# A change to a kernel

A Trainium2 kernel in Tile. Each change is traced through the code before it is run; then its result is given, and at the end why.

## The inputs

From the reference program:

~~~python
kernel_name = 'mk_perceiver_d1_seqx_r2_7116a6'
~~~

The reference program's inputs, by name, type and shape:

~~~text
x: float32 [1, 512, 512]
ctx_1024: float32 [1, 8192, 512]
L0_xattn_gamma_x: float32 [512]
L0_xattn_beta_x: float32 [512]
L0_xattn_gamma_l: float32 [512]
L0_xattn_beta_l: float32 [512]
L0_xattn_Wq: float32 [512, 512]
L0_xattn_Wkv: float32 [512, 1024]
L0_xattn_Wo: float32 [512, 512]
L0_attn_Wq: float32 [8, 512, 512]
L0_attn_bq: float32 [8, 512]
L0_attn_Wk: float32 [8, 512, 512]
L0_attn_bk: float32 [8, 512]
L0_attn_Wv: float32 [8, 512, 512]
L0_attn_bv: float32 [8, 512]
L0_attn_Wo: float32 [8, 512, 512]
L0_attn_bo: float32 [8, 512]
L0_attn_ln1_s: float32 [8, 512]
L0_attn_ln1_b: float32 [8, 512]
L0_attn_Wf1: float32 [8, 512, 2048]
L0_attn_bf1: float32 [8, 2048]
L0_attn_Wf2: float32 [8, 2048, 512]
L0_attn_bf2: float32 [8, 512]
L0_attn_ln2_s: float32 [8, 512]
L0_attn_ln2_b: float32 [8, 512]
L0_ffn_controller: float32 [512, 16, 4]
L0_ffn_f1: float32 [512, 16, 4, 64]
L0_ffn_f2: float32 [16, 4, 64, 512]
L0_ffn_bias: float32 [16, 4, 64]
~~~

## The kernel

This version passes the check below. Parts that the changes do not touch are left out, as marked.

~~~python
from contextlib import ExitStack, nullcontext
import concourse.bass as bass
import concourse.tile as tile
from concourse import mybir
from concourse._compat import with_exitstack
from concourse.masks import make_identity
F32 = mybir.dt.float32
I32 = mybir.dt.int32
AF = mybir.ActivationFunctionType
ALU = mybir.AluOpType
AX = mybir.AxisListType
PSUM = bass.MemoryType.PSUM
DRAM = bass.MemoryType.DRAM
P = 128
D = 512
DC = D // P
T = 512
TT = T // P
CTX = 8192
BLK = 512
NBLK = CTX // BLK
SPT = 4
NT = NBLK // SPT
NCHUNK = (CTX + T) // P
HD = 64
NPAIR = 4
NL = 8
DFF = 2048
NF = DFF // P
GS = 16
NG = T // GS
NES = 64
SCALE = HD**-0.5
C_GX, C_BX, C_GL, C_BL = 0, 4, 8, 12
C_BQ, C_BK, C_BV = 16, 48, 80
C_BF1 = 112
C_EB = C_BF1 + NL * NF
C_S1, C_B1, C_S2, C_B2 = (C_EB + NES // 2 + i * NL * DC for i in range(4))
NCOL = C_B2 + NL * DC
R_BO, R_S1, R_B1, R_BF2, R_S2, R_B2 = range(6)
K_MASK, K_GM, K_TIE, K_PICK = 0, 512, 520, 536
NSQ = NES * (P // GS) // P
NC = K_PICK
NK = NC + NSQ * P
# ... lines 45 to 48 left out
):
    nc = tc.nc
    def pool(name, bufs, space=None, stack=ctx, **kw):
        if space is not None:
            kw["space"] = space
        return stack.enter_context(tc.tile_pool(name=name, bufs=bufs, **kw))
# ... lines 55 to 57 left out
    BIGW = DC * 512
    def big_tile(p, name):
        return p.tile([P, BIGW], F32, tag="big", name=name)
    ident = cpool.tile([P, P], F32, name="ident")
    make_identity(nc, ident)
    x_sb = res.tile([P, TT, D], F32, name="x_sb")
    col = cpool.tile([P, NCOL], F32, name="col")
    def stt(eng, out, a, c, b, op0, op1):
        if eng is nc.vector:
            return eng.scalar_tensor_tensor(out, a, c, b, op0, op1)
        eng.tensor_scalar(out, a, c, None, op0)
        return eng.tensor_tensor(out, out, b, op1)
    latest = [None]
    def rsqrt_of(var, n, eps, eng=nc.vector):
        ve = small.tile([P, n], F32, tag=f"ve{n}", name="ve")
        eng.tensor_scalar(ve, var, eps, None, ALU.add)
        vh = small.tile([P, n], F32, tag=f"vh{n}", name="vh")
        eng.tensor_scalar(vh, ve, -0.5, None, ALU.mult)
        yg = small.tile([P, n], I32, tag=f"yg{n}", name="yg")
        eng.tensor_scalar(yg, ve.bitcast(I32), -0.5, float(0x5F3759DF), ALU.mult, ALU.add)
        y = yg.bitcast(F32)
        for _ in range(3):
            t = small.tile([P, n], F32, tag=f"nt{n}", name="nt")
            if n == 1:
                stt(eng, t, y, y, vh, ALU.mult, ALU.mult)
            else:
                eng.tensor_tensor(t, y, y, ALU.mult)
                eng.tensor_tensor(t, t, vh, ALU.mult)
            y2 = small.tile([P, n], F32, tag=f"ny{n}", name="ny")
            latest[0] = stt(eng, y2, t, 1.5, y, ALU.add, ALU.mult)
            y = y2
        return y
    def moments(src, n):
        mv = small.tile([P, n, 2], F32, tag=f"mv{n}", name="mv")
        for i in range(n):
            st = small.tile([P, 6], F32, tag="st", name="st")
            nc.vector.bn_stats(st, src[:, i, :])
            nc.vector.bn_aggr(mv[:, i, :], st)
        return mv
    def normalize(dst, src, n, eps, roots=None):
        mv, r = roots or (moments(src, n), None)
        if r is None:
            r = rsqrt_of(mv[:, :, 1], n, eps)
        for i in range(n):
            last = nc.vector.tensor_scalar(
                dst[:, i, :], src[:, i, :], mv[:, i, 0:1], r[:, i : i + 1], ALU.subtract, ALU.mult
            )
        return last
    def weights(p, src, name, queue=nc.sync):
        w = big_tile(p, name)[:, : DC * 512].rearrange("p (c f) -> p c f", c=DC)
        queue.dma_start(out=w, in_=src.rearrange("(c p) f -> p c f", p=P))
        return w
# ... lines 110 to 121 left out
    def rows_tile(name):
        return cbp.tile([P, D], F32, tag="rows", name=name)
    def kv_tile(name):
        return kvp.tile([P, BLK], F32, tag="kv", name=name)
    def bank(name, shape=None):
        return ps_s.tile(shape or [P, BLK], F32, tag="s", name=name)
    loaded = [None]
    def load_rows(tiles, src, engines=(nc.sync,)):
        for t, dst in enumerate(tiles):
            loaded[0] = engines[t % len(engines)].dma_start(out=dst, in_=src[t * P : (t + 1) * P, :])
    mvs, roots = {}, {}
    behind, copied, newest = [None, None], [None], [None, None]
    def queued(behind_of):
        return tc.issue_after(behind_of[0].ins) if behind_of[0] else nullcontext()
    def moments_of(b, t):
        if t == 0:
            mvs[b] = small.tile([P, TT, 2], F32, tag="mvx", name="mvx")
        st = small.tile([P, 6], F32, tag="st", name="st")
        with queued(behind):
            nc.vector.bn_stats(st, rows_of[b][t])
            nc.vector.bn_aggr(mvs[b][:, t, :], st)
    def roots_of(b):
        eng = nc.gpsimd if b > 2 else nc.vector
        with queued(behind):
            r = rsqrt_of(mvs[b][:, :, 1], TT, 1e-5, eng)
        n = small.tile([P, TT], F32, tag="nmr", name="nmr")
        stt(eng, n, mvs[b][:, :, 0], -1.0, r, ALU.mult, ALU.mult)
        roots[b] = r, n
    def centre(b, t):
        src = rows_of[b][t]
        r, n = roots[b]
        if b == 1 and t % 2:
            nc.vector.tensor_scalar(src, src, r[:, t : t + 1], n[:, t : t + 1], ALU.mult, ALU.add)
            return
        with queued(copied):
            nc.scalar.activation(src, src, AF.Identity, bias=n[:, t : t + 1], scale=r[:, t : t + 1])
    def normalizing(b):
        yield from ((1 + t // 2, moments_of, b, t) for t in range(TT))
        yield (3, roots_of, b)
        yield from ((6 + t // 2, centre, b, t) for t in range(TT))
    wkv = wpool.tile([P, 2, DC, D], F32, tag="wkv", name="wkv")
    ones = cpool.tile([P, HD], F32, name="ones")
    nc.gpsimd.memset(ones, 1.0)
    qT = xpool.tile([P, NPAIR, T], F32, tag="qT", name="qT")
    oT = [xpool.tile([P, 2, T], F32, tag=f"oT{p}", name=f"oT{p}") for p in range(2)]
# ... lines 167 to 169 left out
    def transpose_rows(b, dc, gcol, bcol):
        tiles = rows_of[b]
        pt = bank("pt")
        for t in range(TT):
            nc.tensor.transpose(pt[:, t * P : (t + 1) * P], tiles[t][:, dc * P : (dc + 1) * P], ident)
        xT[b, dc] = xnp.tile([P, BLK], F32, tag="xn", name="xn")
        scale, shift = (col[:, c + dc : c + dc + 1] for c in (gcol, bcol))
        if b == 1 and dc % 2:
            nc.vector.tensor_scalar(xT[b, dc], pt, scale, shift, ALU.mult, ALU.add)
        else:
            nc.scalar.activation(xT[b, dc], pt, AF.Identity, bias=shift, scale=scale)
    def keys_of(b, j):
        pk = bank("pk")
# ... lines 183 to 187 left out
        if half == 0:
            for c in ("cos0", "sin0", "sin1", "cos1"):
                part[c] = tmp.tile([P, BLK], F32, tag=c, name=c)
        if b == 0:
            nc.scalar.copy(part["cos" + str(half)], pk)
        else:
            for i, c in enumerate(("cos", "sin")):
                nc.vector.tensor_tensor(part[c + str(half)], pk, trigs[b][:, i, :], ALU.mult)
        if half == 0:
            return
        lo, hi = part["cos0"], part["cos1"]
        if b:
            nc.gpsimd.tensor_tensor(lo, lo, part["sin1"], ALU.subtract)
            nc.gpsimd.tensor_tensor(hi, hi, part["sin0"], ALU.add)
        for p in (j - 1, j):
            k_sb[b, p] = kv_tile(f"k{b}_{p}")
# ... lines 204 to 208 left out
    def values_of(b, t):
        pv = bank("pv")
        for dc in range(DC):
            nc.tensor.matmul(
                pv, xT[b, dc][:, t * P : (t + 1) * P], wkv[:, 1, dc, :], start=(dc == 0), stop=(dc == DC - 1)
            )
        for p in range(NPAIR):
            if t == 0:
                v_sb[b, p] = kv_tile(f"v{b}_{p}")
            nc.scalar.copy(v_sb[b, p][:, t * P : (t + 1) * P], pv[:, p * P : (p + 1) * P])
    wo_last, x_last = [], []
    def fetch_block(b):
        rows_of[b] = [rows_tile(f"cb{t}") for t in range(TT)]
        load_rows(
            rows_of[b], cx[(b - 1) * BLK : b * BLK, :], (nc.sync, nc.scalar) if b == 1 else (nc.sync,)
        )
        if b == 1:
            with tc.issue_after(loaded[0].ins):
                nc.scalar.dma_start(out=col, in_=cols)
            fetch_weights(0)
        trigs[b] = xpool.tile([P, 2, BLK], F32, tag="trig", name="tg", bufs=1)
        nc.sync.dma_start(out=trigs[b], in_=trig[:, b - 1])
    def normalize_block(b):
        for _, f, *a in normalizing(b):
            f(*a)
    def fetch_last():
        wo_last.extend(rows_tile(f"wo{p}") for p in range(NPAIR))
        load_rows(wo_last, wo_x)
    def fetch_weights(i):
        nc.sync.dma_start(out=wkv[:, i], in_=wkv_x[:, i * D : (i + 1) * D].rearrange("(c p) f -> p c f", p=P))
# ... lines 239 to 259 left out
    for p in range(NPAIR):
        pk = bank("pq")
        for dc in range(DC):
            nc.tensor.matmul(
                pk, wqx[dc][:, p * P : (p + 1) * P], xT[0, dc], start=(dc == 0), stop=(dc == DC - 1)
            )
        nc.vector.tensor_scalar(qT[:, p, :], pk, SCALE, None, ALU.mult)
    for j in range(DC):
        keys_of(0, j)
        values_of(0, j)
    normalize_block(2)
    STEP = 3.25
    units, met, k = [], [0] * NPAIR, 0
    while min(met) < NCHUNK:
        p = k % NPAIR
        upto = min(NCHUNK, int(3 + STEP * k)) if k else 4
        if upto > met[p]:
            units.append((p, met[p], upto))
# ... lines 278 to 284 left out
    def at(s, f, *a):
        todo.setdefault(s, []).append((f, a))
    for b in range(2, NBLK + 1):
        begin, gap = 8 * (b - 2), 1 if b < NBLK else 2
        for dc in range(DC):
            if dc == 2 and b > 2:
                at(begin, values_of, b - 1, TT - 1)
            at(begin, transpose_rows, b, dc, C_GX, C_BX)
# ... lines 293 to 301 left out
    def score(u, i):
        p, c0, c1 = units[u]
        b, o = divmod((c0 + i) * P, BLK)
        pc = [ps_s.tile([P, T], F32, tag="s", name="pc") for h in range(2)]
# ... lines 306 to 308 left out
        sc = scores[u, i] = sp.tile([P, 2, T], F32, tag="s", name="sc")
        for h in range(2):
            copied[0] = nc.scalar.copy(sc[:, h, :], pc[h])
            if i == 1:
                if h == 0:
                    mx[u] = xpool.tile([P, 2, T], F32, tag="mx", name="mx")
# ... lines 315 to 317 left out
    def maxima(u):
        p = units[u][0]
        new = small.tile([P, 2 * TT], F32, tag="mrow", name="mrow", bufs=8)
# ... lines 321 to 330 left out
        if p in mrow:
            a = alpha[u] = small.tile([P, 2 * TT], F32, tag="alpha", name="alpha", bufs=4)
            nc.gpsimd.tensor_tensor(a, mrow[p], new, ALU.subtract)
            nc.scalar.activation(a, a, AF.Exp)
        mrow[p] = new
    def maxima_rows(u):
        mbc[u] = ps_m.tile([P, 2, T], F32, tag="m", name="mbc")
        m = mrow[units[u][0]]
        for c in range(2 * TT):
            h, qc = divmod(c, TT)
            nc.tensor.transpose(
                mbc[u][:, h, qc * P : (qc + 1) * P], m[:, c : c + 1].to_broadcast([P, P]), ident
            )
    def shrink(u):
# ... lines 345 to 354 left out
        nc.vector.tensor_tensor(
            oT[p], oT[p], pa.unsqueeze(1).to_broadcast([P, 2, T]), ALU.mult
        )
    def exponentials(u, i, late=False):
        sc = scores[u, i]
        with tc.issue_after((newest if late else behind)[1].ins):
            nc.vector.tensor_tensor(sc, sc, mbc[u], ALU.subtract)
        nc.scalar.activation(sc, sc, AF.Exp)
        if u in direct:
            return
        if i == 1:
            es[u] = (
                xpool.tile([P, 2, T], F32, tag="es", name="es") if u % 2 or units[u][2] < NCHUNK else
                xpool.tile([P, 2, BLK], F32, tag="trig", name="es", bufs=1)
            )
            nc.gpsimd.tensor_tensor(es[u], scores[u, 0], sc, ALU.add)
        elif i:
            nc.gpsimd.tensor_tensor(es[u], es[u], sc, ALU.add)
    def weigh(u, i):
        p, c0, c1 = units[u]
        b, t = divmod(c0 + i, TT)
        if i == 0:
            po[u] = bank("po") if u == len(size) - 2 else ps_o.tile([P, T], F32, tag="o", name="po")
# ... lines 378 to 385 left out
        for h in range(2) if u in direct else ():
            nc.tensor.matmul(
                pds[u][h * HD : (h + 1) * HD, :], ones, scores[u, i][:, h, :],
                start=(i == 0), stop=(i == c1 - c0 - 1),
            )
# ... lines 391 to 393 left out
    direct = {len(size) - 1}
    finals = sorted(range(NPAIR), key=lambda p: last_of[p])
    def project(ps, tiles):
        for t in tiles:
            if ps[0] == finals[0]:
                pcs.append(bank("pc") if t == TT - 1 else ps_s.tile([P, D], F32, tag="s", name="pc"))
            for p in ps:
                nc.tensor.matmul(
                    pcs[t], outT[p][:, t * P : (t + 1) * P], wo_last[p],
                    start=(p == finals[0]), stop=(p == finals[-1]),
                )
    def gather(dst, src, u):
        if u in alpha:
            nc.vector.tensor_tensor(dst, src, dst, ALU.add)
        else:
            nc.scalar.copy(dst, src)
    def sums(u):
        p = units[u][0]
        pd = pds[u] if u in direct else bank("pd")
        for h in range(2) if u not in direct else ():
            nc.tensor.matmul(pd[h * HD : (h + 1) * HD, :], ones, es[u][:, h, :], start=True, stop=True)
        gather(oT[p][:, 1, :], pd, u)
    def sums_by_query(u):
        p = units[u][0]
        pt = bank("psr", [P, TT, P])
        for qc in range(TT):
            nc.tensor.transpose(pt[:, qc, :], oT[p][:, 1, qc * P : (qc + 1) * P], ident)
        recip[p] = small.tile([P, TT, 2], F32, tag="recip", name="recip", bufs=2)
        nc.vector.reciprocal(recip[p], pt[:, :, 0:P:HD])
    def ones_over(u):
        p = units[u][0]
        pb = bank("pb")
        for qc in range(TT):
            for h in range(2):
                nc.tensor.matmul(
                    pb[h * HD : (h + 1) * HD, qc * P : (qc + 1) * P],
                    recip[p][:, qc, h : h + 1].to_broadcast([P, HD]), ident,
                    start=True, stop=True,
                )
        outT[p] = kv_tile(f"out{p}")
        nc.vector.tensor_tensor(outT[p], oT[p][:, 0, :], pb, ALU.mult)
    late_maxima, late_exponentials, late_weigh = (
        (lambda u: maxima(u)), (lambda u, i: exponentials(u, i, True)), (lambda u, i: weigh(u, i))
    )
    last = -1
    for u, n in enumerate(size):
        at(end[u], maxima if end[u] in pieced else late_maxima, u)
# ... lines 441 to 443 left out
        span = size[u + 1] if u + 1 < len(size) else n
        first = last + 1 if u + 2 < len(size) else 0
        for i in range(n):
            d = end[u] + 1 + i * span // n // 2
            at(d, late_exponentials if d in end[-3:] else exponentials, u, i)
            last = max(d + 1, first)
            at(last, late_weigh if u == len(size) - 2 and last == end[-1] else weigh, u, i)
        at(last, sums, u)
        if u == last_of[units[u][0]] and u + 1 < len(size):
            at(last + 1, sums_by_query, u)
            at(last + 2, ones_over, u)
    rank = {maxima_rows: 0, maxima: 2, exponentials: 3, shrink: 4, ones_over: 4, weigh: 5, sums: 6, late_weigh: 6.5, late_maxima: 7, late_exponentials: 8}
    for d in range(max(todo) + 1):
        behind[1] = behind[0]
        for s in steps[2 * d : 2 * d + 2]:
            score(*s)
        for f, a in sorted(todo.get(d, []), key=lambda e: rank.get(e[0], 1)):
            f(*a)
    x_last.extend(kv_tile(f"xl{t}") for t in range(TT))
# ... lines 463 to 467 left out
    for t in range(TT):
        project(finals[3:] if t == 0 else finals, (t,))
        with tc.issue_after(latest[0].ins) if t else nullcontext():
            nc.vector.tensor_tensor(x_sb[:, t, :], pcs[t], x_last[t], ALU.add)
        if t == 0:
# ... lines 473 to 476 left out
    def attention_weights(l):
        return [weights(big, m[l], f"{n}{l}") for m, n in ((wk, "wk"), (wq, "wq"), (wv, "wv"), (wo, "wo"))]
    def hidden_weights(l):
        w = []
        w.append([weights(big, wf1[l][:, i * 512 : (i + 1) * 512], f"w1_{l}_{i}") for i in range(4)])
        w.append([weights(big, wf2[l][i * 512 : (i + 1) * 512, :], f"w2_{l}_{i}") for i in range(4)])
        return w
    first = attention_weights(0), hidden_weights(0)
    fc_ = pool("f_c", 1)
    w_c = fc_.tile([P, DC, NES], F32, name="w_c")
    nc.sync.dma_start(out=w_c, in_=ctrl.rearrange("(c p) e -> p c e", p=P))
    cst = fc_.tile([P, NC], F32, name="cst")
    nc.sync.dma_start(out=cst, in_=consts[:, :NC])
    pick = fc_.tile([NES, NSQ, P], F32, name="pick")
    nc.sync.dma_start(
        out=pick, in_=consts[:NES, K_PICK : K_PICK + NSQ * P].rearrange("s (q r) -> s q r", q=NSQ)
    )
    perm = fc_.tile([NES, T], F32, name="perm")
    def transpose_into(dst, src, t, space, tag):
        pt = space.tile([P, DC, P], F32, tag=tag, name="pt")
        for dc in range(DC):
            nc.tensor.transpose(pt[:, dc, :], src[:, dc * P : (dc + 1) * P], ident)
        return nc.scalar.copy(dst[:, :, t * P : (t + 1) * P], pt)
    with ExitStack() as s_:
        mm = pool("ps_mm", 5, PSUM, stack=s_)
        acc = pool("ps_acc", 3, PSUM, stack=s_)
        cpl = pool("s_cur", 2, stack=s_)
        rpool = pool("s_rows", 1, stack=s_)
        gpool = pool("s_g", 4, stack=s_)
        hpool = pool("s_h", NF, stack=s_)
        e_ = ExitStack()
        qkv = pool("s_qkv", 2, stack=e_, side="right")
        fea = pool("s_fea", 4, stack=e_, side="right")
        H = T // 2
        eps = rpool.tile([P, 1], F32, name="eps")
        nc.vector.memset(eps, 1e-6)
        ncol = rpool.tile([P, C_BV - C_BQ], F32, name="ncol")
        nc.vector.tensor_scalar(ncol, col[:, C_BQ:C_BV], -1.0, None, ALU.mult)
        def elu1(ps, c, e, accum=None):
            n = ps.shape[-1]
            m = qkv.tile([P, n], F32, tag=f"m{n}", name="m")
            nc.scalar.activation(m, ps, AF.Relu, bias=ncol[:, c - C_BQ : c - C_BQ + 1], scale=-1.0)
            r = qkv.tile([P, n], F32, tag=f"r{n}", name="r")
            nc.scalar.activation(r, ps, AF.Relu, bias=col[:, c : c + 1])
            nc.scalar.activation(m, m, AF.Exp, scale=-1.0)
            nc.vector.scalar_tensor_tensor(m, m, -1.0, r, ALU.add, ALU.add)
            if accum is None:
                nc.scalar.activation(e, m, AF.Identity, bias=ones[:, 0:1])
            else:
                nc.vector.tensor_scalar(e, m, 1.0, None, ALU.add, ALU.add, accum_out=accum)
        def feature(ps, w, c0, xT, t0=0, n=T):
            for dc in range(DC):
                nc.tensor.matmul(
                    ps[:, t0 : t0 + n], w[:, dc, c0 : c0 + P], xT[:, dc, t0 : t0 + n],
                    start=(dc == 0), stop=(dc == DC - 1),
                )
        def features(k7, chunks, xT, turns, done, normed):
            held = {}
            def product(i, t0=0, n=T):
                if t0 == 0:
                    held[i] = mm.tile([P, T], F32, tag="mm", name="ps")
                feature(held[i], *chunks[i], xT, t0, n)
            if 1 in turns:
                for p in range(2):
                    k7.p12(p, 0, P, False)
                turns[1]()
                product(0, 0, P)
                for p in range(2):
                    k7.p12(p, P, P, False)
                product(0, P, P)
            else:
                for p in range(2):
                    k7.p12(p, 0, H, False)
                product(0, 0, H)
            product(1, 0, H)
            turns[2]()
            with tc.issue_after(normed.ins) if normed else nullcontext():
                for p in range(2):
                    k7.take(p)
            product(2, 0, H)
            turned = turns[3]()
            for t in range(2):
                k7.token_sums(t)
            with tc.issue_after(turned.ins):
                for i in range(3):
                    done(i, held[i], 0, H)
            for t in (2, 3):
                for i in range(2):
                    product(i, t * P, P)
            product(2, H, H)
            with tc.issue_after(turned.ins):
                for i in range(3):
                    done(i, held[i], H, H)
            k7.rest((0, 1))
            for i in range(3, len(chunks)):
                product(i)
                done(i, held[i], 0, T)
        class Seven:
            def __init__(self, chunks, xT, sums_w, sums_x, tiles, out):
                self.chunks, self.xT, self.tiles, self.out = chunks, xT, tiles, out
                self.sw = [[sums_w[i][:, j] for i, j in ((2 * b, 0), (2 * b, 1), (2 * b + 1, 0), (2 * b + 1, 1))] for b in range(2)]
                self.sx = sums_x
                self.held, self.ps, self.o = {}, {}, {}
            def a(self, p, i, j):
                w, c0 = self.chunks[2 * p + i]
                return w[:, 2 * j : 2 * j + 2, c0 : c0 + P]
            def b(self, i, j, t0=0, n=H):
                return self.xT[:, 2 * i : 2 * i + 2, j * H + t0 : j * H + t0 + n]
            def weight_sums(self, p, which):
                if 2 * p >= len(self.chunks):
                    return
                s1, s2, s3, s4 = self.sw[p % 2]
                of = {
                    1: (s1, self.a(p, 1, 0), self.a(p, 1, 1), ALU.add),
                    2: (s2, s1, self.a(p, 0, 0), ALU.subtract),
                    3: (s3, self.a(p, 0, 0), self.a(p, 1, 0), ALU.subtract),
                    4: (s4, self.a(p, 0, 1), s2, ALU.subtract),
                }
                for i in which:
                    nc.gpsimd.tensor_tensor(*of[i])
            def token_sums(self, t):
                t1, t2, t3, t4 = (x[:, :, t * P : (t + 1) * P] for x in self.sx)
                b11, b12, b21, b22 = (self.b(i, j, t * P, P) for i in range(2) for j in range(2))
                nc.vector.tensor_tensor(t1, b12, b11, ALU.subtract)
                nc.vector.tensor_tensor(t2, b22, t1, ALU.subtract)
                nc.gpsimd.tensor_tensor(t3, b22, b12, ALU.subtract)
                return nc.vector.tensor_tensor(t4, b21, t2, ALU.subtract)
            def product(self, ps, lhs, rhs):
                for k in range(2):
                    nc.tensor.matmul(ps, lhs[:, k], rhs[:, k], start=(k == 0), stop=(k == 1))
            def bank(self, *halves):
                b = acc.tile([P, 2, H], F32, tag="acc", name="pw")
                for j, h in enumerate(halves):
                    self.ps[h] = b[:, j, :]
            def p12(self, p, t0=0, n=H, taken=True):
                if t0 == 0:
                    self.held[p] = mm.tile([P, 2, H], F32, tag="mm", name="ps")
                p1, p2 = (self.held[p][:, j, :] for j in range(2))
                for j, ps in enumerate((p1, p2)):
                    self.product(ps[:, t0 : t0 + n], self.a(p, 0, j), self.b(j, 0, t0, n))
                if t0 + n == H and taken:
                    self.take(p)
            def take(self, p):
                p1, p2 = (self.held[p][:, j, :] for j in range(2))
                o0, o1 = self.o[p] = self.tiles(p)
                nc.scalar.copy(o1[:, :H], p1)
                nc.vector.tensor_tensor(o0[:, :H], o1[:, :H], p2, ALU.add)
                self.out(2 * p, o0, 0, H)
            def p5(self, p, t0=0, n=H):
                self.product(self.ps[p, 5][:, t0 : t0 + n], self.sw[p % 2][0], self.sx[0][:, :, t0 : t0 + n])
            def p6(self, p, t0=0, n=H):
                self.product(self.ps[p, 6][:, t0 : t0 + n], self.sw[p % 2][1], self.sx[1][:, :, t0 : t0 + n])
            def p7(self, p):
                self.product(self.ps[p, 7], self.sw[p % 2][2], self.sx[2])
            def p3(self, p):
                self.product(self.ps[p, 3], self.sw[p % 2][3], self.b(1, 1))
            def rest(self, pairs):
                for i in (5, 6):
                    self.bank(*((p, i) for p in pairs))
                    for p in pairs:
                        (self.p5 if i == 5 else self.p6)(p)
                self.bank(*((p, 7) for p in pairs))
                for f in (self.add6, self.p7, self.add7, self.add5, self.p4):
                    for p in pairs:
                        f(p)
                self.bank(*((p, 3) for p in pairs))
                for f in (self.p3, self.add3):
                    for p in pairs:
                        f(p)
            def add6(self, p):
                o0, o1 = self.o[p]
                nc.vector.tensor_tensor(o0[:, H:], o1[:, :H], self.ps[p, 6], ALU.add)
            def add7(self, p):
                o0, o1 = self.o[p]
                nc.vector.tensor_tensor(o1[:, :H], o0[:, H:], self.ps[p, 7], ALU.add)
            def add5(self, p):
                o0, o1 = self.o[p]
                nc.vector.tensor_tensor(o0[:, H:], o0[:, H:], self.ps[p, 5], ALU.add)
                nc.vector.tensor_tensor(o1[:, H:], o1[:, :H], self.ps[p, 5], ALU.add)
            def add3(self, p):
                o = self.o[p][0]
                nc.vector.tensor_tensor(o[:, H:], o[:, H:], self.ps[p, 3], ALU.add)
                self.out(2 * p, o, H, H)
            def p4(self, p):
                ps = self.held[p][:, 1, :]
                self.product(ps, self.a(p, 1, 1), self.sx[3])
                o = self.o[p][1]
                last = nc.vector.tensor_tensor(o[:, :H], o[:, :H], ps, ALU.add)
                self.out(2 * p + 1, o, 0, T)
                return last
        class SevenBack:
            N = NF // 2
            def __init__(self, hT, w_2, midT):
                self.hT, self.w_2, self.midT, self.s, self.t = hT, w_2, midT, {}, {}
            def a(self, t, q, i, j):
                t += i
                return self.hT[2 * q + j][:, t * P : (t + 1) * P]
            def b(self, q, i, j):
                fc = 2 * q + i
                return self.w_2[fc // 4][:, fc % 4, j * H : (j + 1) * H]
            def token_sums(self, t, q):
                s = fea.tile([P, 4, P], F32, tag="y", name="sh")
                s1, s2, s3, s4 = self.s[t, q] = [s[:, i, :] for i in range(4)]
                e = nc.gpsimd
                e.tensor_tensor(s1, self.a(t, q, 1, 0), self.a(t, q, 1, 1), ALU.add)
                e.tensor_tensor(s2, s1, self.a(t, q, 0, 0), ALU.subtract)
                e.tensor_tensor(s3, self.a(t, q, 0, 0), self.a(t, q, 1, 0), ALU.subtract)
                e.tensor_tensor(s4, self.a(t, q, 0, 1), s2, ALU.subtract)
            def places(self, q):
                if q in (5, 6):
                    return [self.midT[:, 2 * (q - 5) + i // 2, i % 2 * H : (i % 2 + 1) * H] for i in range(4)]
                if q == 7:
                    tags = f"m{H}", f"m{H}", f"r{H}", f"r{H}"
                    return [qkv.tile([P, H], F32, tag=g, name="tw") for g in tags]
                p, tag = {0: (fea, "k"), 1: (fea, "k"), 2: (qkv, f"m{T}"), 3: (qkv, f"r{T}"), 4: (fea, "q")}[q]
                kw = {"bufs": 2} if tag == "q" else {}
                t = [p.tile([P, 2, H], F32, tag=tag, name="tw", **kw) for _ in range(2)]
                return [t[i // 2][:, i % 2, :] for i in range(4)]
            def weight_sums(self, q):
                t1, t2, t3, t4 = self.t[q] = self.places(q)
                e = nc.vector
                e.tensor_tensor(t1, self.b(q, 0, 1), self.b(q, 0, 0), ALU.subtract)
                e.tensor_tensor(t2, self.b(q, 1, 1), t1, ALU.subtract)
                e.tensor_tensor(t3, self.b(q, 1, 1), self.b(q, 0, 1), ALU.subtract)
                e.tensor_tensor(t4, self.b(q, 1, 0), t2, ALU.subtract)
            def product(self, t, ps, q, i):
                s, w = self.s.get((t, q)), self.t[q]
                lhs, rhs = {
                    1: lambda: (self.a(t, q, 0, 0), self.b(q, 0, 0)),
                    2: lambda: (self.a(t, q, 0, 1), self.b(q, 1, 0)),
                    3: lambda: (s[3], self.b(q, 1, 1)), 4: lambda: (self.a(t, q, 1, 1), w[3]),
                    5: lambda: (s[0], w[0]), 6: lambda: (s[1], w[1]), 7: lambda: (s[2], w[2]),
                }[i]()
                nc.tensor.matmul(
                    ps[i], lhs, rhs, start=(q == 0 and i in (1, 2, 6, 5, 4)),
                    stop=(q == self.N - 1 and i in (1, 2, 7, 3, 4)),
                )
            def products(self, t, bias, between, next_sums):
                g0, g1 = (gpool.tile([P, D], F32, tag="g", name="g") for _ in range(2))
                lo, hi = slice(0, H), slice(H, D)
                ps = {}
                def bank(*two):
                    b = mm.tile([P, 2, H], F32, tag="mm", name="pb")
                    for j, i in enumerate(two):
                        ps[i] = b[:, j, :]
                def add(dst, x, i):
                    nc.vector.tensor_tensor(dst, x, ps[i] if isinstance(i, int) else i, ALU.add)
                bank(1, 2)
                for i in (1, 2):
                    for q in range(self.N):
                        self.product(t, ps, q, i)
                add(g1[:, lo], bias[:, lo], 1)
                add(g0[:, hi], bias[:, hi], 1)
                add(g0[:, lo], g1[:, lo], 2)
                for two in ((6, 7), (5, 3), (4,)):
# ... lines 732 to 755 left out
        def finish(ps, old, bias, t, eng, g=None):
            if g is None:
                g = gpool.tile([P, D], F32, tag="g", name="g")
                nc.vector.tensor_tensor(g, ps, bias, ALU.add)
            nc.scalar.activation(g, g, AF.Gelu_apprx_tanh)
            nc.vector.tensor_tensor(g, g, old[:, t, :], ALU.add)
            mv = small.tile([P, 1, 2], F32, tag="mv1", name="mv")
            st = small.tile([P, 6], F32, tag="st", name="st")
            nc.vector.bn_stats(st, g)
            nc.vector.bn_aggr(mv[:, 0, :], st)
            r = rsqrt_of(mv[:, :, 1], 1, 1e-6)
            if eng is None:
                return g, mv[:, 0, 0:1], r
            if eng is nc.vector:
                last = nc.vector.tensor_scalar(g, g, mv[:, 0, 0:1], r, ALU.subtract, ALU.mult)
            else:
                n = small.tile([P, 1], F32, tag="nmr1", name="nmr")
                last = nc.vector.scalar_tensor_tensor(n, mv[:, 0, 0:1], -1.0, r, ALU.mult, ALU.mult)
                nc.scalar.activation(g, g, AF.Identity, bias=n, scale=r)
            return g, last
        def affine(dst, g, scale, shift, eng=nc.vector):
            eng.tensor_tensor(dst, g, scale, ALU.mult)
            eng.tensor_tensor(dst, dst, shift, ALU.add)
        def turn(dst, g, t, c_scale, c_shift):
            pt = acc.tile([P, DC, P], F32, tag="acc", name="pt")
            for dc in range(DC):
                nc.tensor.transpose(pt[:, dc, :], g[:, dc * P : (dc + 1) * P], ident)
            for dc in range(DC):
                last = nc.scalar.activation(
                    dst[:, dc, t * P : (t + 1) * P], pt[:, dc, :], AF.Identity,
                    bias=col[:, c_shift + dc : c_shift + dc + 1], scale=col[:, c_scale + dc : c_scale + dc + 1],
                )
            return last
        def returned(t, chunks, pf=None):
            pf = acc.tile([P, D], F32, tag="acc", name="pf") if pf is None else pf
            for fc in chunks:
                nc.tensor.matmul(
                    pf, hT[fc][:, t * P : (t + 1) * P], w_2[fc // 4][:, fc % 4, :],
                    start=(fc == 0), stop=(fc == NF - 1),
                )
            return pf
        cur = cpl.tile([P, TT, D], F32, tag="cur", name="cur0")
        curT = cpl.tile([P, DC, T], F32, tag="curT", name="curT0")
        last = None
        for t in range(TT):
            with tc.issue_after(last.ins) if t else nullcontext():
                last = normalize(cur[:, t : t + 1], x_sb[:, t : t + 1], 1, 1e-5, rooted.get(t))
        s_.enter_context(tc.manual_schedule(engines={nc.tensor.engine}))
        transpose_into(curT, cur[:, 0, :], 0, acc, "acc")
        turns = {t: lambda dst=curT, src=cur[:, t, :], t=t: transpose_into(dst, src, t, acc, "acc") for t in (1, 2, 3)}
        def keys_of_layer(w_k, xT):
            sw = [hpool.tile([P, 2, 2, P], F32, tag="h", name="sw") for _ in range(4)]
            k7 = Seven([(w_k, ac * P) for ac in range(DC)], xT, sw, None, None, None)
            for p in range(2):
                k7.weight_sums(p, (1, 2, 3, 4))
            return k7
        for l in range(NL):
            w_k, w_q, w_v, w_o = ahead if l else first[0]
            w_1, w_2 = hidden_weights(l) if l else first[1]
            row = []
            for i in range(6):
                rt = rpool.tile([P, D], F32, tag="row", name=f"row{l}_{i}", bufs=9)
                nc.scalar.dma_start(out=rt, in_=rows[l, i].partition_broadcast(P))
                row.append(rt)
            kf, qf, y, vt = {}, {}, {}, {}
            ks = small.tile([P, 5, DC], F32, tag="ks", name="ks", bufs=2)
            total, left = ks[:, 2, :], [DC]
            def keys_taken(ac, o, t0, n):
                j = 2 if n == T else t0 // H
                o = o[:, t0 : t0 + n]
                elu1(o, C_BK + l * DC + ac, o, ks[:, j, ac : ac + 1])
                if t0:
                    nc.vector.tensor_tensor(total[:, ac : ac + 1], ks[:, 0, ac : ac + 1], ks[:, 1, ac : ac + 1], ALU.add)
                if t0 + n == T:
                    left[0] -= 1
                if not left[0]:
                    nc.vector.tensor_scalar(ks[:, 3, :], total, 1e-30, None, ALU.max)
                    nc.vector.reciprocal(ks[:, 3, :], ks[:, 3, :])
                    nc.vector.tensor_scalar(ks[:, 4, :], ks[:, 3, :], -1e-6, None, ALU.mult)
                    for ac in sorted(qf):
                        weighed(ac)
            def keys_tiles(p):
                for ac in (2 * p, 2 * p + 1):
                    kf[ac] = fea.tile([P, T], F32, tag="k", name="kf")
                return kf[2 * p], kf[2 * p + 1]
            def weighed(ac):
                y[ac] = fea.tile([P, T], F32, tag="y", name="y")
                nc.scalar.activation(y[ac], qf[ac], AF.Ln, bias=eps, scale=total[:, ac : ac + 1])
                nc.scalar.activation(y[ac], y[ac], AF.Exp, scale=-1.0)
                nc.gpsimd.tensor_scalar(
                    y[ac], y[ac], ks[:, 4, ac : ac + 1], ks[:, 3, ac : ac + 1], ALU.mult, ALU.add
                )
            def taken(i, ps, t0, n):
                ac = i % DC
                ts = slice(t0, t0 + n)
                ps = ps[:, ts]
                if i < DC:
                    if t0 == 0:
                        qf[ac] = (
                            fea.tile([P, T], F32, tag="q", name="qf", bufs=2) if ac < 2
                            else hpool.tile([P, T], F32, tag="h", name="qf")
                        )
                    elu1(ps, C_BQ + l * DC + ac, qf[ac][:, ts])
                    if not left[0] and t0 + n == T:
                        weighed(ac)
                else:
                    c = C_BV + l * DC + ac
                    kvs = small.tile([P, 1], F32, tag="kvs", name="kvs")
                    nc.vector.scalar_tensor_tensor(
                        kf[ac], ps, col[:, c : c + 1], kf[ac], ALU.add, ALU.mult, accum_out=kvs
                    )
                    nc.vector.tensor_scalar(y[ac], y[ac], kvs, None, ALU.mult)
                    vt[ac] = y[ac]
            k7 = k7 if l else keys_of_layer(w_k, curT)
            k7.sx = [hpool.tile([P, 2, H], F32, tag="h", name="sx") for _ in range(4)]
            k7.tiles, k7.out = keys_tiles, keys_taken
            features(k7, [(w, ac * P) for w in (w_q, w_v) for ac in range(DC)], curT, turns, taken, last if l else None)
            mid = cpl.tile([P, TT, D], F32, tag="cur", name="mid")
            midT = cpl.tile([P, DC, T], F32, tag="curT", name="midT")
            c1, c2 = (C_S1 + l * DC, C_B1 + l * DC), (C_S2 + l * DC, C_B2 + l * DC)
            gs = {}
            for t in range(TT):
                po = acc.tile([P, D], F32, tag="acc", name=f"po_{l}_{t}")
                for ac in range(DC):
                    if t == TT - 1 and ac == 2:
                        turn(midT, gs[0], 0, *c1)
                    nc.tensor.matmul(
                        po, vt[ac][:, t * P : (t + 1) * P], w_o[:, ac, :], start=(ac == 0), stop=(ac == DC - 1)
                    )
                gs[t], last = finish(po, cur, row[R_BO], t, nc.scalar)
            turns = {t: lambda dst=midT, g=gs[t], t=t, c=c1: turn(dst, g, t, *c) for t in (1, 2, 3)}
            hT = {}
            def hidden(fc, h, t0, n):
                c = C_BF1 + l * NF + fc
                h = h[:, t0 : t0 + n]
                nc.scalar.activation(h, h, AF.Gelu_apprx_tanh, bias=col[:, c : c + 1])
            def hidden_tiles(p):
                for fc in (2 * p, 2 * p + 1):
                    hT[fc] = hpool.tile([P, T], F32, tag="h", name="h")
                return hT[2 * p], hT[2 * p + 1]
# ... lines 896 to 900 left out
            )
            with tc.issue_after(last.ins):
                for i in range(1, 5):
                    for p in range(2):
# ... lines 905 to 936 left out
            for p in range(2, NF // 2):
# ... lines 938 to 949 left out
                s7.weight_sums(p + 2, (1, 2, 3, 4))
                last = s7.p4(p)
                with tc.issue_after(last.ins):
                    if p >= NF // 2 - 2:
                        for q in range(8) if p == NF // 2 - 1 else ():
# ... lines 955 to 959 left out
                if p - 2 < TT:
                    with tc.issue_after(last.ins):
                        affine(mid[:, p - 2, :], gs[p - 2], row[R_S1], row[R_B1])
            def next_sums(t):
                def f(q):
                    if q + 4 < back.N:
                        back.token_sums(t, q + 4)
                    elif t == 0 and l + 1 < NL:
                        back.token_sums(2, q + 4 - back.N)
                return f
            cur = cpl.tile([P, TT, D], F32, tag="cur", name="cur")
            if l + 1 == NL:
                break
            curT = cpl.tile([P, DC, T], F32, tag="curT", name="curT")
            def between(q):
                if q in (2, 4):
                    turn(curT, gs[q // 2 - 1], q // 2 - 1, *c2)
                if q == 4:
                    made.append(keys_of_layer(ahead[0], curT))
            made = []
            for t in (0, 2):
# ... lines 981 to 983 left out
                for i in range(2):
                    gs[t + i], last = finish(None, mid, None, t + i, nc.vector, g[i])
                with tc.issue_after(last.ins):
                    for i in (1, 0) if t else (0, 1):
                        affine(cur[:, t + i, :], gs[t + i], row[R_S2], row[R_B2], nc.gpsimd if t else nc.vector)
            turns = {t: lambda dst=curT, g=gs[t], t=t, c=c2: turn(dst, g, t, *c) for t in (2, 3)}
            k7 = made[0]
        pfs = dict(enumerate(back.products(0, row[R_BF2], lambda q: None, next_sums(0))))
        e_.close()
# ... lines 993 to 995 left out
        z, zT = cur, cpl.tile([P, DC, T], F32, tag="curT", name="zT")
        selT = [fs.tile([P, NES, NG], F32, name=f"selT{dc}") for dc in range(DC)]
        GT = P // GS
        bds = {}
        def token_of(shape, name):
            return rpool.tile(shape, F32, tag="row", name=name, bufs=9)
        for t in range(TT):
            nc.gpsimd.tensor_tensor(x_sb[:, t, :], x_sb[:, t, :], row[R_B2], ALU.add)
        def renewed(t):
            g, mean, r = finish(pfs[t], mid, row[R_BF2], t, None, pfs[t] if t < 2 else None)
            nc.vector.scalar_tensor_tensor(g, g, mean, row[R_S2], ALU.subtract, ALU.mult)
            nc.vector.scalar_tensor_tensor(x_sb[:, t, :], g, r, x_sb[:, t, :], ALU.mult, ALU.add)
            normalize(z[:, t : t + 1], x_sb[:, t : t + 1], 1, 1e-5)
        def turned(t):
            transpose_into(zT, z[:, t, :], t, mm, "mm")
        def chosen(t):
            ts = slice(t * P, (t + 1) * P)
            pl = mm.tile([NES, P], F32, tag="mm", name="pl")
            for dc in range(DC):
                nc.tensor.matmul(pl, w_c[:, dc, :], zT[:, dc, ts], start=(dc == 0), stop=(dc == DC - 1))
            lg = ft.tile([NES, GT, GS], F32, tag="lg", name="lg")
            nc.vector.tensor_tensor(
# ... lines 1018 to 1020 left out
            gm = ft.tile([NES, GT], F32, name="gm")
            nc.vector.tensor_reduce(gm, lg, AX.X, ALU.max)
            nc.vector.tensor_tensor(
                perm[:, ts].rearrange("p (g s) -> p g s", s=GS), lg,
                gm.unsqueeze(2).to_broadcast([NES, GT, GS]), ALU.is_equal,
            )
        def spread(t):
            pp = mm.tile([P, NES], F32, tag="mm", name="pp")
            nc.tensor.transpose(pp, perm[:, t * P : (t + 1) * P], ident[:NES, :NES])
            bds[t] = token_of([P, NES, GT], "bd")
            nc.vector.tensor_tensor(
                bds[t], pp.unsqueeze(2).to_broadcast([P, NES, GT]),
                cst[:, K_GM : K_GM + GT].unsqueeze(1).to_broadcast([P, NES, GT]), ALU.mult,
            )
        def selected(t, dc):
            psl = mm.tile([P, NES, GT], F32, tag="mm", name="psl")
            nc.tensor.matmul(
                psl.rearrange("p e g -> p (e g)"), z[:, t, dc * P : (dc + 1) * P],
                bds[t].rearrange("p e g -> p (e g)"), start=True, stop=True,
            )
            eng = nc.vector.tensor_copy if (t, dc) in by_dve else nc.scalar.copy
            eng(selT[dc].rearrange("p e (g t) -> p e g t", t=TT)[:, :, :, t], psl)
        by_dve = (0, 0), (3, 0), (3, 2)
        px = []
        def taking(q):
            pe = mm.tile([P, T], F32, tag="mm", name="pe")
            nc.tensor.matmul(pe, pick[:, q, :], perm, start=True, stop=True)
            px.append(token_of([P, T], f"px{q}"))
            nc.vector.tensor_tensor(px[q], pe, cst[:, K_MASK : K_MASK + T], ALU.mult)
        between = {
            (2, 3): ((turned, 0),), (3, 0): ((chosen, 0),), (3, 1): ((spread, 0), (turned, 1)),
# ... lines 1052 to 1062 left out
        for o in range(4):
            w_f2.append([hpool.tile([P, D], F32, tag="h", name=f"f2_{o}_{k}") for k in range(4)])
            for k in range(4):
                nc.sync.dma_start(out=w_f2[o][k], in_=f2[o * 512 + k * P : o * 512 + (k + 1) * P, :])
        for o in (4, 5):
            w = cpl.tile([P, DC, D], F32, tag=("curT", "cur")[o % 2], name=f"f2_{o}")
# ... lines 1069 to 1091 left out
        it2 = [
            cpl.tile([P, TT, D], F32, tag=("curT", "cur")[q % 2], name=f"it2_{q}") for q in range(NSQ)
        ]
        po = [
            (acc if t < 3 else mm).tile([P, D], F32, tag="acc" if t < 3 else "mm", name=f"po_f{t}")
# ... lines 1097 to 1099 left out
        def inner(o):
            pi = mm.tile([P, 2, HD], F32, tag="mm", name="pi")
            for e in range(2):
                for dc in range(DC):
                    for k in range(4):
                        c = 2 * k + e
                        nc.tensor.matmul(
                            pi[k * NG : (k + 1) * NG, e, :], selT[dc][:, 8 * o + c, :],
                            w_f1[o][:, dc, c * HD : (c + 1) * HD], start=(dc == 0), stop=(dc == DC - 1),
                        )
            pics[o] = ft.tile([P, 2, HD], F32, tag="lg", name="pic")
            nc.scalar.copy(pics[o], pi)
        def features_first(o):
            pt = mm.tile([P, 4, NG], F32, tag="mm", name="pti")
            nc.tensor.transpose(
                pt.rearrange("p k g -> p (k g)"), pics[o].rearrange("p e f -> p (e f)"), ident
            )
            i = inn[o // 4][:, 4 * (o % 4) : 4 * (o % 4) + 4, :]
            bcol = col[:, C_EB + 4 * o : C_EB + 4 * o + 4]
            nc.vector.tensor_tensor(i, pt, bcol.unsqueeze(2).to_broadcast([P, 4, NG]), ALU.add)
            nc.vector.tensor_scalar(i, i, 0.0, None, ALU.max)
        def outer(o):
            pis = [mm.tile([P, D], F32, tag="mm", name=f"pis{e}") for e in range(2)]
# ... lines 1123 to 1129 left out
            for e in range(2):
                it = token_of([P, D], "it") if e else gpool.tile([P, D], F32, tag="g", name="it")
                (nc.scalar.copy if e else nc.vector.tensor_copy)(it, pis[e])
                j = 2 * (o % 2) + e
                for t in range(TT):
                    (nc.sync if e else nc.gpsimd).dma_start(
                        out=it2[o // 2][j * NG : (j + 1) * NG, t, :],
                        in_=it.rearrange("(r t) d -> t r d", t=TT)[t],
                    )
        def returning(q):
            for t in range(TT):
                nc.tensor.matmul(
                    po[t], px[q][:, t * P : (t + 1) * P], it2[q][:, t, :], start=(q == 0), stop=(q == NSQ - 1)
                )
        NO = NES // 8
# ... lines 1145 to 1158 left out
        for t in range(TT):
            y = gpool.tile([P, D], F32, tag="g", name="y")
# ... lines 1161 to 1178 left out
def kernel(**inputs):
# ... lines 1180 to 1184 left out
    def by_feature(v):
        return v.reshape(-1, P).T
    cols = np.concatenate(
        [by_feature(v) for v in (
            xa["gamma_x"], xa["beta_x"], xa["gamma_l"], xa["beta_l"],
            at["bq"], at["bk"], at["bv"], at["bf1"], ff["bias"],
            at["ln1_s"], at["ln1_b"], at["ln2_s"], at["ln2_b"],
        )], axis=1,
# ... lines 1193 to 1207 left out
    for name, v in send.items():
        v = np.ascontiguousarray(v)
        arrays[f"in_{name}"] = v
        args.append(
            nc.dram_tensor(f"in_{name}", v.shape, mybir.dt.from_np(v.dtype), kind="ExternalInput").ap()
        )
    out = nc.dram_tensor("out_0", (T, D), F32, kind="ExternalOutput")
    args.append(out.ap())
    with tile.TileContext(nc) as tc:
        perceiver_kernel(tc, *args)
    r = run_bass_kernel_spmd(nc, [arrays], core_ids=[0])
    return r.results[0]["out_0"].reshape(1, T, D)
~~~

## The check

Each version is built for the chip and then run in the instruction-level simulator with its race detector on. The run must end, and the outputs must be finite and agree with the reference within bounds. A version can fail by a data race, a semaphore race, a deadlock, NaN or inf, wrong values, a read of memory that it has not written, or a refusal by the build. The simulator fills memory that was never written with NaN and refuses most reads of bytes that still belong to an earlier tile. Tile gives a tile its slot at its first write; tiles of one tag take their slots in the order in which the code first writes them, while other ready work may be reordered; a deadlock over slots is found when the kernel is built. The race detector takes semaphore waits and drains, with what follows from them, as order. Queue order serves between TensorE's matmuls and transposes, except in the row-tile case below; on another engine it does not order a compute instruction's write after an earlier compute instruction's read, whatever the distance. It also counts as data races, when nothing orders them, two engines on one PSUM bank and 32-partition quadrant, reads included; two matmuls from different row tiles of one tiling mode into one bank and quadrant; and two Pool instructions in which different Q7 cores both read or both write the same 16 partitions, the cores being counted from each operand's start partition. A wait on an engine's compute instruction covers its earlier compute instructions. Most reads of SBUF or PSUM bytes last written under another tensor's name are refused, padding included.

## Change 1, to the kernel above

~~~diff
--- before.py
+++ after.py
@@ -510,20 +510,26 @@
         H = T // 2
         eps = rpool.tile([P, 1], F32, name="eps")
         nc.vector.memset(eps, 1e-6)
+        neps = rpool.tile([P, 1], F32, name="neps")
+        nc.scalar.activation(neps, eps, AF.Ln)
+        nc.scalar.activation(neps, neps, AF.Exp, scale=-1.0)
+        nc.vector.reciprocal(neps, neps)
+        nc.vector.tensor_scalar(neps, neps, -1.0, None, ALU.mult)
         ncol = rpool.tile([P, C_BV - C_BQ], F32, name="ncol")
         nc.vector.tensor_scalar(ncol, col[:, C_BQ:C_BV], -1.0, None, ALU.mult)
         def elu1(ps, c, e, accum=None):
             n = ps.shape[-1]
             m = qkv.tile([P, n], F32, tag=f"m{n}", name="m")
-            nc.scalar.activation(m, ps, AF.Relu, bias=ncol[:, c - C_BQ : c - C_BQ + 1], scale=-1.0)
+            if accum is None:
+                nc.scalar.activation(m, ps, AF.Relu, bias=ncol[:, c - C_BQ : c - C_BQ + 1], scale=-1.0)
+            else:
+                nc.vector.tensor_scalar(m, ps, ncol[:, c - C_BQ : c - C_BQ + 1], 0.0, ALU.subtract, ALU.min)
             r = qkv.tile([P, n], F32, tag=f"r{n}", name="r")
             nc.scalar.activation(r, ps, AF.Relu, bias=col[:, c : c + 1])
-            nc.scalar.activation(m, m, AF.Exp, scale=-1.0)
-            nc.vector.scalar_tensor_tensor(m, m, -1.0, r, ALU.add, ALU.add)
-            if accum is None:
-                nc.scalar.activation(e, m, AF.Identity, bias=ones[:, 0:1])
-            else:
-                nc.vector.tensor_scalar(e, m, 1.0, None, ALU.add, ALU.add, accum_out=accum)
+            last = nc.scalar.activation(m, m, AF.Exp, scale=-1.0 if accum is None else 1.0)
+            nc.gpsimd.tensor_scalar(m, m, -1.0, None, ALU.add)
+            nc.vector.scalar_tensor_tensor(e, m, 1.0, r, ALU.add, ALU.add, accum_out=accum)
+            return last
         def feature(ps, w, c0, xT, t0=0, n=T):
             for dc in range(DC):
                 nc.tensor.matmul(
@@ -831,20 +837,22 @@
                 if not left[0]:
                     nc.vector.tensor_scalar(ks[:, 3, :], total, 1e-30, None, ALU.max)
                     nc.vector.reciprocal(ks[:, 3, :], ks[:, 3, :])
-                    nc.vector.tensor_scalar(ks[:, 4, :], ks[:, 3, :], -1e-6, None, ALU.mult)
-                    for ac in sorted(qf):
-                        weighed(ac)
+                    nc.vector.tensor_scalar(ks[:, 4, :], ks[:, 3, :], neps, None, ALU.mult)
             def keys_tiles(p):
                 for ac in (2 * p, 2 * p + 1):
                     kf[ac] = fea.tile([P, T], F32, tag="k", name="kf")
                 return kf[2 * p], kf[2 * p + 1]
-            def weighed(ac):
-                y[ac] = fea.tile([P, T], F32, tag="y", name="y")
-                nc.scalar.activation(y[ac], qf[ac], AF.Ln, bias=eps, scale=total[:, ac : ac + 1])
-                nc.scalar.activation(y[ac], y[ac], AF.Exp, scale=-1.0)
-                nc.gpsimd.tensor_scalar(
-                    y[ac], y[ac], ks[:, 4, ac : ac + 1], ks[:, 3, ac : ac + 1], ALU.mult, ALU.add
-                )
+            def weighed(e):
+                for ac in range(DC):
+                    y[ac] = fea.tile([P, T], F32, tag="y", name="y")
+                    with tc.issue_after(e.ins):
+                        e = nc.scalar.activation(y[ac], qf[ac], AF.Ln, bias=eps, scale=total[:, ac : ac + 1])
+                for ac in range(DC):
+                    with tc.issue_after(e.ins):
+                        nc.scalar.activation(y[ac], y[ac], AF.Exp, scale=-1.0)
+                    nc.gpsimd.tensor_scalar(
+                        y[ac], y[ac], ks[:, 4, ac : ac + 1], ks[:, 3, ac : ac + 1], ALU.mult, ALU.add
+                    )
             def taken(i, ps, t0, n):
                 ac = i % DC
                 ts = slice(t0, t0 + n)
@@ -855,9 +863,9 @@
                             fea.tile([P, T], F32, tag="q", name="qf", bufs=2) if ac < 2
                             else hpool.tile([P, T], F32, tag="h", name="qf")
                         )
-                    elu1(ps, C_BQ + l * DC + ac, qf[ac][:, ts])
-                    if not left[0] and t0 + n == T:
-                        weighed(ac)
+                    e = elu1(ps, C_BQ + l * DC + ac, qf[ac][:, ts])
+                    if ac == DC - 1:
+                        weighed(e)
                 else:
                     c = C_BV + l * DC + ac
                     kvs = small.tile([P, 1], F32, tag="kvs", name="kvs")
~~~

### Trace

**Step 1, the hunks.**
- Hunk 1a: a new `neps` tile in `rpool`, `[P, 1]` F32 with its own tag. It is filled by two ScalarE activations and two VectorE instructions, before `ncol`.
- Hunk 1b: `elu1` changes. Key calls (with `accum`) make `m` on VectorE; query calls keep ScalarE. The subtraction of 1 goes to Pool, the final sum to one `scalar_tensor_tensor` with `accum_out`. The Exp is returned. Tags `m256`/`m512` and `r256`/`r512` are kept.
- Hunk 2: `ks[:, 4, :]` is made from `neps` instead of `-1e-6`; `weighed` is no longer called from `keys_taken`. It now covers all four chunks, Ln first, then Exp, with `issue_after` edges.
- Hunk 3: `taken` calls `weighed(e)` at `ac == DC - 1`.

**Step 2, `neps`.** Who writes it, and is each operand legal? `nc.vector.memset(eps, 1e-6)` writes `eps` first. `nc.scalar.activation(neps, eps, AF.Ln)` gives about -13.8155. Exp with `scale=-1.0` gives about 1e6, `nc.vector.reciprocal` about 1e-6, and the multiply about -1e-6. All four write or read `neps` under its own name, in SBUF, and Tile supplies the semaphores between ScalarE and VectorE. The growth is one `[P, 1]` tile, and the whole SBUF total cannot be formed.

The use `nc.vector.tensor_scalar(ks[:, 3, :]` with `neps` as pointer scalar is a `[P, 1]` fp32 operand, which the Trainium skill's VectorE page allows beside an fp32 stream. The value differs from -1e-6 only by the errors of Ln, Exp and the reciprocal.

**Step 3, key values in `elu1`.** Does the sign work with the changed Exp scale? For keys, `ALU.subtract, ALU.min` with `ncol = -b` and `0.0` gives min(x + b, 0). The Exp has `scale` 1.0, so `m` = exp(min(x + b, 0)), at most 1. For queries, relu(-(x + b)) and `scale=-1.0` give the same. The index `c - C_BQ` for keys begins at 32 and ends at 63; `ncol` has `C_BV - C_BQ` = 64 columns, so it stays inside.

Pool makes m - 1. Then `scalar_tensor_tensor(e, m, 1.0, r, ALU.add, ALU.add, ...)` gives (m - 1 + 1) + r, the same quantity as ((m - 1) + r) + 1 apart from rounding. It cannot be negative, so Ln of `qf * total + eps` has a positive argument.

**Step 4, `accum_out`.** Could the accumulator form give something other than a sum? `kvs` in `taken` uses `scalar_tensor_tensor` with `ALU.add, ALU.mult` and `accum_out=kvs`. The linear attention needs that as a sum over tokens, so the accumulator adds whatever op1 is; here op1 is add as well. The destination `ks[:, j, ac : ac + 1]` is as before: j = 0 and 1 for the halves of chunks 0 and 2, j = 2 for chunks 1 and 3. `ks[:, 0, 1]` is never written and never read. For queries `accum_out=None` means no accumulator.

**Step 5, aliasing.** For keys `ps` and `e` are the same slice of `o`. The readers of `o` are the VectorE `tensor_scalar` into `m` and the ScalarE Relu into `r`; the writer is the final sum, which reads `r` and follows `m`. The write after the ScalarE read of `o` is a tracked dependency, and the sum waits on `r` in any case. The VectorE read of `o` reaches it through Exp and Pool waits. No access remains unordered.

**Step 6, Pool.** `nc.gpsimd.tensor_scalar(m, m, -1.0, None, ALU.add)`: `m` comes from `qkv`, in SBUF, so the rule that GpSimd cannot touch PSUM is met. It starts at partition 0 and covers all 128, so core k works on partitions 16k to 16k+15 for input and output. Neighbouring Pool work (`weight_sums`, `token_sums`, the `y` scaling) uses the same partition split. No two cores share partitions.

**Step 7, when `weighed` runs.** Is `ks` complete before Ln is traced? In `features`, `done` runs for i = 0, 1, 2 in halves, then `k7.rest((0, 1))`, then i = 3 with `t0 = 0, n = T`. `left` starts at 4. `p4` for p = 0 and 1 calls `out(2 * p + 1, o, 0, T)`: 4 to 2. `add3` calls `out(2 * p, o, H, H)` twice: 2 to 0, where `ks[:, 3, :]` and `ks[:, 4, :]` are made, once.

Only afterwards is chunk 3 done, so `weighed(e)` is called once, with `qf[0..3]` all traced and `total` written in all four columns. For i = 4 to 7 `taken` reads `y[ac]`, already set. The missing calls leave no chunk unweighed.

**Step 8, slots and cycles.** Tag `y` in `fea` has 4 slots. The four first writes are the Lns, in code order 0 to 3. Earlier holders are the `sh` tiles of the previous layer, read by TensorE products ahead of this layer's products. Their release needs nothing from here.

The edges: Ln 0 follows `e`, the Exp of chunk 3; each Ln follows the previous; each Exp follows Ln 3. Could `e` depend on any Ln? It needs `held[3]`, slots of `m512`/`r512`, and `col`. The `m512` slots were held by keys 1 and 3, freed by their VectorE sums, which need Relu, Exp and Pool, but no `y`. The `mm` bank of `held[3]` is freed by the two Relu reads. `held[4]` to `held[7]` are freed by the `kvs` instruction, which needs the keys only. TensorE, manually ordered, therefore never waits on Ln before the `w_o` products. `qf[0]` and `qf[1]` are released later than before, but tag `q` is next taken by `places(4)`, much further on. No cycle exists.

**Step 9, cross-engine first writes.** `m256` is first written by VectorE for keys and ScalarE for queries. For l > 0 `take` sits behind `normed`, a VectorE instruction from the preceding `finish`; query halves sit behind `turned`, a ScalarE instruction fed by that same normalization. Both edges point to earlier work, so a query tile waiting for its turn behind a key tile waits on something that can finish.

**Step 10, names and returns.** `last` in `elu1` is local. `nc.scalar.activation` returns an instruction with `.ins`, as `turn` and `turned.ins` show. In `with tc.issue_after(e.ins): e = ...` the old `e` is taken on entry. `ones` and `eps` remain in use. `chosen` and other partly omitted functions do not decide this change.

**Step 11, weighing.** No fault was followed to a failure. The riskiest new access is Ln reading `total` and `qf[0..3]` in the moved `weighed`; `k7.rest((0, 1))` ahead of `for i in range(3, len(chunks))` closes it. A small residue remains in unseen space totals and scheduling. The forecast is that the version passes.

Verdict before the run: it passes the check (chance of passing: 88 in 100).

### Result

The version passed the check.

## Why change 1 passed

A near version produced NaN or inf:

~~~text
NonfiniteError: dt.float32@ps_8347_set:[[512, 128], [1, 256]]_acted has 44 nonfinite elements, 0.13427734375%
~~~

From that version to this one (the hunks that bear on the fault; 4 others are left out):

~~~diff
--- before.py
+++ after.py
@@ -511,11 +511,22 @@
         eps = rpool.tile([P, 1], F32, name="eps")
         nc.vector.memset(eps, 1e-6)
+        neps = rpool.tile([P, 1], F32, name="neps")
+        nc.scalar.activation(neps, eps, AF.Ln)
+        nc.scalar.activation(neps, neps, AF.Exp, scale=-1.0)
+        nc.vector.reciprocal(neps, neps)
+        nc.vector.tensor_scalar(neps, neps, -1.0, None, ALU.mult)
+        ncol = rpool.tile([P, C_BV - C_BQ], F32, name="ncol")
+        nc.vector.tensor_scalar(ncol, col[:, C_BQ:C_BV], -1.0, None, ALU.mult)
         def elu1(ps, c, e, accum=None):
             n = ps.shape[-1]
             m = qkv.tile([P, n], F32, tag=f"m{n}", name="m")
-            last = nc.scalar.activation(m, ps, AF.Exp, bias=col[:, c : c + 1])
+            if accum is None:
+                nc.scalar.activation(m, ps, AF.Relu, bias=ncol[:, c - C_BQ : c - C_BQ + 1], scale=-1.0)
+            else:
+                nc.vector.tensor_scalar(m, ps, ncol[:, c - C_BQ : c - C_BQ + 1], 0.0, ALU.subtract, ALU.min)
             r = qkv.tile([P, n], F32, tag=f"r{n}", name="r")
             nc.scalar.activation(r, ps, AF.Relu, bias=col[:, c : c + 1])
-            nc.gpsimd.tensor_scalar(m, m, 1.0, -1.0, ALU.min, ALU.add)
+            last = nc.scalar.activation(m, m, AF.Exp, scale=-1.0 if accum is None else 1.0)
+            nc.gpsimd.tensor_scalar(m, m, -1.0, None, ALU.add)
             nc.vector.scalar_tensor_tensor(e, m, 1.0, r, ALU.add, ALU.add, accum_out=accum)
             return last
~~~

The easiest place to break was the exponent inside `elu1`. The near version took `nc.scalar.activation(m, ps, AF.Exp, bias=col[:, c : c + 1])` of the unbounded product plus bias, and clamped only afterwards with `ALU.min`. A large positive argument overflows fp32 before the clamp can act.

The message fits. Its access is 128 partitions by 256 columns with row step 512, and 44 of 32768 elements is 0.13427734375%. The name `ps` and the half width point to a query half in `held[i]`; keys pass a `kf` slice. `take` also copies such a slice of a bank named `ps`, but a copy makes no finite value nonfinite. The message does not print the instruction; of the printed activations that read such a slice, only the Exp can overflow.

In this version the clamp comes first. Queries form relu(-(x + b)) and take `AF.Exp` with scale -1.0; keys form min(x + b, 0) with `ALU.subtract, ALU.min` and use scale 1.0. Either way the exponent's argument is at most 0 and the result at most 1. The positive part travels only through `r`. The kernel before the change had the same protection in the first of its two Relu activations, for keys and queries alike.

The deciding rule comes from the message and the code: a nonfinite activation result fails the check, even if a later `min` would have made it finite.

On a chip. No chip run of this version is shown, and a pass in the simulator leaves that open.

The trace in hindsight. Step 3 decided it: "exp(min(x + b, 0)), at most 1", with queries giving the same. Step 11 ranked the moved Ln reads as riskiest, while the near failure lay in the exponent.

Step 8 has one false reason: the `kvs` instruction "needs the keys only". It also needs a slot of tag `kvs`, which an earlier `y[ac]` multiply releases, and that multiply follows Ln and Exp. The buffer count of `small` is not printed, so "never waits on Ln" was unproved. No cycle follows, since the Lns need only keys, queries and `y` slots released by earlier work, and the key and query products precede the value products. Step 2 also quotes the wrong line for `neps`: it is the multiply into `ks[:, 4, :]` that takes it, not the `ALU.max` into `ks[:, 3, :]`.

The pass settles space and slot order for the build, and ordering for the simulator.

To carry over. When an ELU-style feature is rewritten around an exponential whose argument can be large and positive, check that the argument is clamped to at most 0 before the Exp, because a clamp after it leaves a nonfinite activation result, where the Exp overflows, that this check refuses.
